# A change to a kernel

A Trainium2 kernel in raw Bass. Each change is traced through the code before it is run; then its result is given, and at the end why.

## The inputs

The reference program's inputs, by name, type and shape:

~~~text
L0_attn_x: float32 [8, 512, 128]
L0_attn_Wq: float32 [128, 128]
L0_attn_bq: float32 [128]
L0_attn_Wdown: float32 [128, 32]
L0_attn_bdown: float32 [32]
L0_attn_Wup: float32 [32, 256]
L0_attn_bup: float32 [256]
L0_attn_Wout: float32 [128, 128]
L0_attn_bout: float32 [128]
L0_ffn_ln1_weight: float32 [128]
L0_ffn_ln1_bias: float32 [128]
L0_ffn_ln2_weight: float32 [128]
L0_ffn_ln2_bias: float32 [128]
L0_ffn_qkv_weight: float32 [192, 128]
L0_ffn_proj_weight: float32 [128, 128]
L0_ffn_router_weight: float32 [128, 8]
L0_ffn_moe_w1: float32 [8, 128, 256]
L0_ffn_moe_w2: float32 [8, 256, 128]
~~~

## The kernel

This version passes the check below. Parts that the changes do not touch are left out, as marked.

~~~python
from contextlib import ExitStack
import numpy as np
import concourse.bass as bass
from concourse import mybir
F32 = mybir.dt.float32
BF16 = mybir.dt.bfloat16
U32 = mybir.dt.uint32
ALU = mybir.AluOpType
ACT = mybir.ActivationFunctionType
AX_X = mybir.AxisListType.X
P = 128
S, T, D = 8, 512, 128
TT = T // P
NT = S * TT
H, HD = 16, 8
LAT = 32
G, QH = 4, 4
GW = (QH + 2) * HD
QKV = G * GW
E, FF, TOPK = 8, 256, 2
FH = FF // P
CAP = int(np.ceil(S * T * TOPK / E * 1.25))
CT = CAP // P
SLOTS = E * CAP
HALVES = NT * E // P
EPS = 1e-5
SCALE = float(1.0 / np.sqrt(np.float32(HD)))
NEG = -3.0e38
TURNS = [(kind, int(h), g) for kind, h in ("z0", "z1", "z2", "x0", "z3", "b0", "x1", "b1", "x2", "x3", "b2", "b3") for g in range(2)]
PIECES = [("qkv", h, j) for h in range(TT) for j in reversed(range(S // 2))]
PIECE_BANK, VALUE_BANK, SUM_BANK = 2, 3, 4
PROJ_GROUPS = [(5, 0, 3), (6, 3, 6), (7, 6, 8)]
PQ = D + E
ZQ = QKV + E
# ... lines 35 to 46 stand in the diff
OUT_AFTER = {0: 1, 2: 2, 3: 3, 6: 4}
POOL_GATES = S - 1
TAIL_BANKS, PE_ROWS = 4, 6
LAST_TURNED, LAST_OUT = (6, 0), (2, 3)
# ... lines 51 to 57 stand in the diff
        def ps(name, shape, dt=F32):
            return ctx.enter_context(nc.psum_tensor(name, shape, dt))
        def sem(name):
            return ctx.enter_context(nc.semaphore(name))
        def room(of, at, *shape):
            n = int(np.prod(shape))
            names = [f"a{k}" for k in range(len(shape))]
            return of[:, at:at + n].rearrange(f"p ({' '.join(names)}) -> p {' '.join(names)}", **dict(zip(names, shape)))
        first = dict(identf=identf, ln1w=ln1w, wqkv=wqkv, ln1b=ln1b, wrouter=wrouter, ln2w=ln2w)
        later = dict(wdown=wdown, bdown=bdown, wq=wq, bq=bq, wupk=wupk, wupv=wupv, wproj=wproj, ln2b=ln2b,
                     wout=wout, bout=bout.rearrange("(o d) -> o d", o=1), ones1=ones1, rev8=rev8, ebase=ebase, dump=dump, tri=tri, allones=allones, earlier=earlier)
        sizes = dict(identf=[P, P], ln1w=[P, 1], ln1b=[P, 1], wqkv=[P, QKV], wdown=[P, LAT], bdown=[LAT, 1], wq=[P, D], bq=[1, D],
                     wupk=[LAT + 1, D], wupv=[LAT + 1, D], wproj=[P, D],
                     ln2w=[P, 1], ln2b=[P, 1], wrouter=[P, E], wout=[P, D], bout=[1, D], ones1=[1, P], rev8=[P, E], ebase=[P, E],
                     dump=[P, TOPK * NT], tri=[P, P], allones=[P, P], earlier=[P, HALVES * NT * E])
        wx = sb("wx", [P, 4, D])
        parts = dict(wq=wx[:, 0, :], wupk=wx[0:LAT + 1, 1, :], wupv=wx[0:LAT + 1, 2, :], bq=wx[0:1, 3, :])
        C = {n: parts[n] if n in parts else sb("c_" + n, sizes[n], BF16 if n in ("tri", "allones", "earlier") else F32) for n in [*first, *later]}
        wz = sb("wz", [P, ZQ])
        keep = sb("keep", [P, 1])
        router = sb("router", [P, 2 * E])
        m33 = sb("m33", [LAT + 1, P])
        eps = sb("eps", [P, 2])
        xn_all = sb("xn_all", [P, TT, S, D])
        rows_all = sb("rows_all", [P, TT * S * ROW])
        block_q = room(rows_all, 0, TT, G, S, QH * HD)
        block_kv = sb("block_kv", [P, TT, S, ZQ - D])
        q_copy = room(block_kv[:].rearrange("p a s c -> p (a s c)"), 0, S, 2 * D)
        z2x = room(rows_all, 0, TT, S, ROW)
        xr = room(rows_all, 0, S, TT, D)
        qkv_h = sb("qkv_h", [P, 3, S, TT * D])
        k_all, v_all = qkv_h[:, 1], qkv_h[:, 2]
# ... lines 90 to 96 stand in the diff
        stat = sb("stat", [P, NT, 6])
        rows_of = "mean spread dev dev_z inv inv_z off off_z dif sq ratio mean2 dev2 inv2 off2".split()
        mom = sb("mom", [P, len(rows_of), NT])
        flat = sb("flat", [P, 8 * CAP])
        zb = room(flat, 0, 2, S, D)
        wpx = room(flat, 10064, PQ)
        zT = room(flat, 2048, 2, S * P)
        bT = room(flat, 4096, S * P)
        block_out = room(flat, 5120, 2, S, D)
        less0, only0 = room(flat, 7168, P), room(flat, 7296, P)
        wqkv_s, router_s = room(flat, 7424, QKV), room(flat, 7616, E)
        spread2, spread2b, wprojT = room(flat, 7680, P), room(flat, 7808, P), room(flat, 7936, P)
        rlog = room(flat, 8064, NT, E)
        rtmp = room(flat, 8320, NT, E)
        xe = room(flat, 0, 2, CT, ROW)
        xeT = room(flat, 2 * CT * ROW, CAP)
        hT = room(flat, 2 * CT * ROW + CAP, FH, CAP)
        ye = room(flat, 2 * CT * ROW + 3 * CAP, 2, CT, D)
        w1_sb = room(flat, 2 * CT * ROW + 5 * CAP, 2, FF)
        w2_sb = room(flat, 2 * CT * ROW + 5 * CAP + 2 * FF, 2, FH, D)
        yg = room(flat, 0, S, TT, TOPK, D)
        aoT = sb("aoT", [P, T])
        def score_pair(s, p):
            return prodA if (s, p) <= (PE_SCORES, 0) else prodC
# ... lines 121 to 125 left out
        def from_key(kind, par, t):
            at = (t * S - t * (t - 1) // 2) * QH * HD
            return room(prod, (2 * kind + par) * 2 * UNIT, 2, UNIT)[:, :, at:at + (S - t) * QH * HD]
        grid = 2 * S * S * QH
        sc = score[:].rearrange("p l m -> p (l m)")[:, 0:grid].rearrange("p (l m t) -> p l m t", l=2, t=S)
        sc2 = [score[:].rearrange("p l m -> p (l m)")[:, (1 + i) * grid:(2 + i) * grid].rearrange("p (l m t) -> p l m t", l=2, t=S) for i in range(2)]
        ssum = [hsum[:, i, :].rearrange("p (l m) -> p l m", l=2) for i in range(2)]
        logit = sb("logit", [P, NT, E])
        best = sb("best", [P, TOPK, NT])
        onehot = room(flat, 2048, TOPK, NT, E)
        place = room(flat, 2560, NT, E)
        kept = room(flat, 2816, NT, E)
        placed = room(flat, 3072, TOPK, NT, E)
        tmp1 = sb("tmp1", [P, NT])
        slot = sb("slot", [P, TOPK, NT])
# ... lines 141 to 148 stand in the diff
        banks = ps("banks", [P, 8 * T])
        bank = [banks[:, i * T:(i + 1) * T] for i in range(8)]
        smax = bank[VALUE_BANK][:, S * G * HD:S * G * HD + 2 * S * QH].rearrange("p (l m) -> p l m", l=2)
        names = """first_in consts_in filled folds_made scaled_made wz_ready wz_kept lat_ready lat_kept wx_ready wx_kept
            router_made turned_w_kept router_ready router_kept wpx_kept
# ... lines 154 to 160 stand in the diff
        W = {n: sem(n) for n in names}
        x_in = [sem(f"x_in{i}") for i in range(TT)]
        w_in, ye_out, y_out = ([sem(f"{n}{i}") for i in range(2)] for n in ("w_in", "ye_out", "y_out"))
# ... lines 164 to 166 left out
        def wait_past(eng, name, count):
            if count > 0:
                eng.wait_ge(W[name] if isinstance(name, str) else name, count)
        n_first, n_consts = 16 * len(first), 16 * len(later)
        chunks = [(i, min(T, CAP - i)) for i in range(0, CAP, T)]
        assert len(chunks) == 3
        PARTS = 3 + 3 * FH + 3
        def mrow(name, h, end=None):
            return mom[:, rows_of.index(name), h * S:(end or h + 1) * S]
        def turn_of(kind, h, g):
            k = TURNS.index((kind, h, g))
            return k + 1, bank[k % 2]
        def piece_of(kind, i, j):
            k = PIECES.index((kind, i, j))
# ... lines 181 to 187 left out
        def block_value(h, par, t):
            return block_kv[:, h, t, 2 * par * 2 * HD:2 * (par + 1) * 2 * HD].rearrange("p (l w) -> p l w", l=2)[:, :, HD:]
        def head_outside(s):
# ... lines 191 to 197 stand in the diff
            return eng.tensor_tensor(dst.rearrange("p (h g d) -> p h g d", h=H, g=H),
                                     (bank[Q_BANK[s]][:, at] if q is None else q).rearrange("p (h d) -> p h d", d=HD).unsqueeze(2).broadcast_to([P, H, H, HD]),
                                     k_all[:, s, at].rearrange("p (g d) -> p g d", d=HD).unsqueeze(1).broadcast_to([P, H, H, HD]), ALU.mult)
        def pv_product(eng, s, a):
            p = score[:, s % 2, a * H * H:(a + 1) * H * H].rearrange("p (h g) -> p h g", g=H)
            v = bank[V_BANK[s]][:, a * D:(a + 1) * D]
            if head_outside(s):
                return eng.tensor_tensor(value_pair(s, a // 2)[:, a % 2, :].rearrange("p (h g d) -> p h g d", g=H, h=H),
                                         p.unsqueeze(3).broadcast_to([P, H, H, HD]),
                                         v.rearrange("p (g d) -> p g d", g=H).unsqueeze(1).broadcast_to([P, H, H, HD]), ALU.mult)
            return eng.tensor_tensor(value_pair(s, a // 2)[:, a % 2, :].rearrange("p (h d g) -> p h d g", g=H, h=H),
                                     p.unsqueeze(2).broadcast_to([P, H, HD, H]),
                                     v.rearrange("p (d g) -> p d g", g=H).unsqueeze(1).broadcast_to([P, H, HD, H]), ALU.mult)
        @block.sync
        def _(sp):
            def load_x(h):
                sp.dma_start(xn_all[:, h], x.rearrange("s (a p) d -> p a s d", p=P)[:, h]).then_inc(x_in[h], 16)
            load_x(0)
            for n, src in first.items():
                sp.dma_start(C[n][:], src).then_inc(W["first_in"], 16)
            for h in range(1, TT):
# ... lines 219 to 231 stand in the diff
            def load_rows(e):
                for q, (at, n) in enumerate(chunks):
                    sp.dma_start(xe[:, e % 2, at // P:(at + n) // P], slots_d[e * CAP + at:e * CAP + at + n, :]
                                 .rearrange("(a p) d -> p a d", p=P)).then_inc(xe_in[3 * (e % 2) + q], 16)
            load_weights(0)
            load_weights(1)
            sp.wait_ge(W["index_done"], 1)
            sp.wait_ge(W["scattered"], 16 * NT * TOPK)
            load_rows(0)
            load_rows(1)
            sp.dma_start(xr, x.rearrange("s (a p) d -> p (s a) d", p=P).rearrange("p (s a) d -> p s a d", a=TT)).then_inc(W["tail_in"], 16)
            for e in range(E - 2):
                sp.wait_ge(W["part_kept"], PARTS * e + 3)
                sp.wait_ge(W["told"], e + 1)
                load_rows(e + 2)
                sp.wait_ge(W["part_ready"], PARTS * (e + 1))
                load_weights(e + 2)
            for par in range(2):
                sp.wait_ge(ye_out[par], 16 * CT * (E // 2))
            for s in range(S):
                sp.dma_start(yg[:, s].rearrange("p a k d -> p a (k d)"),
                             expert_d[1 + s * T * TOPK:1 + (s + 1) * T * TOPK, :].rearrange("(a p k) d -> p a (k d)", p=P, k=TOPK)).then_inc(moe_in[s], 16)
            for s in range(POOL_GATES):
                sp.wait_ge(W["pool_res"], s + 1)
                sp.dma_start(out[s].rearrange("(a p) d -> p a d", p=P), xr[:, s]).then_inc(y_out[s % 2], 16)
            for p in range(2):
                sp.wait_ge(W["res_done"], p + 1)
                sp.dma_start(out[S - 1].rearrange("(a p) d -> p a d", p=P)[:, 2 * p:2 * p + 2], xr[:, S - 1, 2 * p:2 * p + 2]).then_inc(y_out[1], 16)
            sp.wait_ge(y_out[0], 16 * (S // 2))
            sp.wait_ge(y_out[1], 16 * (S // 2 + 1))
# ... lines 262 to 268 stand in the diff
            V.memset(m33[LAT:LAT + 1], 0.0).then_inc(W["filled"], 1)
            V.memset(only0, 0.0)
            dve.wait_ge(W["filled"], 1)
            V.memset(m33[LAT:LAT + 1, 0:1], 1.0)
            V.memset(sc, NEG).then_inc(W["filled"], 1)
            count = {"moments": 0, "route": 0, "own": 0, "q_read": 0, "v_read": 0, "pool_read": 0}
# ... lines 275 to 283 left out
            def spreads(h, end, mean, dev, done):
# ... lines 285 to 292 left out
                V.scalar_tensor_tensor(dev, dif, float(D // 4), sq, ALU.mult, ALU.add).then_inc(W[done], 1)
            def scales(h, end, nth):
                dve.wait_ge(W["dev_done"], nth)
                at = rows_of.index("inv")
# ... lines 297 to 300 left out
                V.scalar_tensor_tensor(mrow("off_z", h, end), mrow("mean", h, end), -1.0, mrow("inv_z", h, end), ALU.mult, ALU.mult).then_inc(W["off_done"], 1)
# ... lines 302 to 313 left out
            def fold():
                dve.wait_ge(W["first_in"], n_first)
                V.tensor_scalar(keep[:], C["identf"][:, 0:1], -1.0, 1.0, ALU.mult, ALU.add)
                V.tensor_copy(only0[:, 0:1], C["ln1b"][:])
                V.tensor_scalar(less0, C["identf"][:], C["identf"][:, 0:1], None, ALU.subtract).then_inc(W["folds_made"], 1)
# ... lines 319 to 332 left out
            def scores_of_unit(u):
# ... lines 334 to 342 left out
                V.tensor_reduce(smax, sc, AX_X, ALU.max).then_inc(W["s_max"], 1)
                dve.wait_ge(W["s_max"], u + 1)
                V.tensor_tensor(sc2[par], sc, smax.unsqueeze(3).broadcast_to([P, 2, S * QH, S]), ALU.subtract).then_inc(W["s_diff"], 1)
            def values_of_unit(u):
# ... lines 347 to 349 left out
                V.tensor_reduce(ssum[par], sc2[par], AX_X, ALU.add).then_inc(W["s_sum"], 1)
# ... lines 351 to 360 left out
            def keep_unit(u):
# ... lines 362 to 366 left out
                for l in range(2):
                    at = (2 * par + l) * QH * HD
# ... lines 369 to 372 left out
            def step(ins):
                link("route", ins)
            by_token = lambda v, h, end: v.rearrange("p (s a) e -> p a s e", a=TT)[:, h:end]
            token_row = lambda v, h, end: v.rearrange("p (s a) -> p a s", a=TT)[:, h:end]
            def residual(h):
                dve.wait_ge(W["piece_kept"], piece_of("qkv", h, 0)[0])
                J = slice(h * S, (h + 1) * S)
                V.tensor_tensor(rlog[:, J], block_kv[:, h, :, QKV - D:], mrow("ratio", h).unsqueeze(2).broadcast_to([P, S, E]), ALU.mult).then_inc(W["row_of_logits"], 1)
# ... lines 381 to 400 left out
            def choices(h, end, nth):
# ... lines 402 to 404 left out
                V.scalar_tensor_tensor(mrow("off2", h, end), mrow("mean2", h, end), -1.0, mrow("inv2", h, end), ALU.mult, ALU.mult).then_inc(W["off2_done"], 1)
# ... lines 406 to 422 left out
                V.tensor_tensor(by_token(mask16[:], h, end), by_token(onehot[:, 0], h, end), by_token(onehot[:, 1], h, end), ALU.add).then_inc(W["mask_done"], 1)
# ... lines 424 to 432 left out
            dve.wait_ge(W["consts_in"], n_consts)
            V.tensor_scalar(ebase1[:], C["ebase"][:], 1.0, None, ALU.add)
            residual(TT - 2)
            spreads(0, TT - 1, "mean2", "dev2", "spread2_done")
# ... lines 437 to 440 left out
            dump = C["dump"][:].rearrange("p (k n) -> p k n", k=TOPK)
            residual(TT - 1)
            spreads(TT - 1, TT, "mean2", "dev2", "spread2_done")
# ... lines 444 to 454 stand in the diff
            step(V.reciprocal(gate[:, 0, :], tmp1[:]))
            V.tensor_copy(z2x[:, :, :, 0], gates[:, 0])
            V.tensor_tensor(z2x[:, :, :, ROW - 2], gates[:, 1], gates[:, 0], ALU.mult)
            dve.wait_ge(W["pos_ready"], 1)
            pos = bank[0][:, 0:NT * E].rearrange("p (n e) -> p n e", e=E)
            flat_ne = lambda v: v.rearrange("p k n e -> p k (n e)")
            step(V.tensor_tensor(place, pos, each(ebase1[:], NT), ALU.add))
# ... lines 462 to 467 stand in the diff
            V.scalar_tensor_tensor(scatter_at[:], slot[:], -1.0, behind, ALU.add, ALU.add).then_inc(W["index_done"], 1)
            def own(ins):
                link("own", ins)
            def pairs(s, p):
                dve.wait_ge(W["q_ready"], s + 1)
                dve.wait_ge(W["k_kept"], s + 1)
                if s in POOL_SCORES and p == 1:
                    n = list(POOL_SCORES).index(s)
                    dve.wait_ge(W["pool_made"], n + 1)
# ... lines 477 to 487 stand in the diff
                link("q_read", m)
                own(V.tensor_reduce(score[:, s % 2, 2 * p * H * H:2 * (p + 1) * H * H], score_pair(s, p).rearrange("p l (m d) -> p (l m) d", d=HD), AX_X, ALU.add))
# ... lines 490 to 503 stand in the diff
                own(V.tensor_reduce(hmax[:, s % 2], src, AX_X, ALU.max))
                V.tensor_tensor(src, src, hmax[:, s % 2].unsqueeze(2).broadcast_to([P, TT * H, H]), ALU.subtract).then_inc(W["row_diff"], 1)
            def totals(s):
                dve.wait_ge(W["row_exp"], s + 1)
                own(V.tensor_reduce(hsum[:, s % 2], rows(score[:, s % 2]), AX_X, ALU.add))
                own(V.reciprocal(hsum[:, s % 2], hsum[:, s % 2]))
            def values(s, p):
                dve.wait_ge(W["v_ready"], s + 1)
                if (s, p) == (0, 1):
                    dve.wait_ge(W["qk_summed"], 1)
# ... lines 514 to 524 left out
            def normalize_last(p):
                at = slice(2 * p * D, 2 * (p + 1) * D)
                V.tensor_tensor(k_all[:, S - 1, at].rearrange("p (m d) -> p m d", d=HD), k_all[:, S - 1, at].rearrange("p (m d) -> p m d", d=HD),
                                hsum[:, (S - 1) % 2, 2 * p * H:2 * (p + 1) * H].unsqueeze(2).broadcast_to([P, 2 * H, HD]), ALU.mult).then_inc(W["ao_done"], 1)
            def normalize(s):
                if s in PE_PV:
                    dve.wait_ge(W["pv_summed"], 2 * PE_PV.index(s) + 2)
                    src = head_bank(s)
                else:
                    src = k_all[:, s]
                V.tensor_tensor(k_all[:, s].rearrange("p (m d) -> p m d", d=HD), src.rearrange("p (m d) -> p m d", d=HD),
                                hsum[:, s % 2].unsqueeze(2).broadcast_to([P, TT * H, HD]), ALU.mult).then_inc(W["ao_done"], 1)
            def row_sum(s):
                dve.wait_ge(moe_in[s], 16)
                n = 2 * (s - PE_ROWS)
                V.tensor_tensor(yg[:, s, :, 0, :], yg[:, s, :, 0, :], yg[:, s, :, 1, :], ALU.add).then_inc(W["row_sum"], 1)
                dve.wait_ge(W["row_sum"], n + 1)
                V.tensor_tensor(yg[:, s, :, 0, :], yg[:, s, :, 0, :], xn_all[:, :, s, :], ALU.add).then_inc(W["row_sum"], 1)
            def gated_last(p):
                at = slice(2 * p * D, 2 * (p + 1) * D)
                dve.wait_ge(W["silu_done"], S)
                dve.wait_ge(W["attn_ready"], S + p)
                V.tensor_tensor(v_all[:, S - 1, at], v_all[:, S - 1, at], bank[LAST_OUT[p]][:, 0:2 * D], ALU.mult).then_inc(W["gate_done"], 1)
                dve.wait_ge(W["gate_done"], p + 1)
                dve.wait_ge(W["tail_in"], 16)
                V.tensor_tensor(xr[:, S - 1, 2 * p:2 * p + 2], xr[:, S - 1, 2 * p:2 * p + 2], v_all[:, S - 1, at].rearrange("p (a d) -> p a d", a=2), ALU.add).then_inc(W["res_done"], 1)
            dve.wait_ge(W["zero_out"], 16 * CT)
            dve.wait_ge(W["zero_rows"], 16 * S)
            pairs(0, 0)
            pairs(0, 1)
            for s in range(S):
                if s < S - 1:
                    differences(s)
# ... lines 558 to 579 left out
        def _(pe):
            M = nc.tensor
# ... lines 582 to 593 left out
            M.matmul(bank[5][:, QKV:ZQ], less0, router_s, start=True, stop=True).then_inc(W["wz_ready"], 1)
# ... lines 595 to 614 left out
            pe.wait_ge(W["consts_in"], n_consts)
            M.matmul(bank[5][0:LAT, 0:D], C["wdown"][:], less0, start=True, stop=True)
            M.transpose(bank[5][:, D:2 * D], C["wproj"][:], C["identf"][:]).then_inc(W["lat_ready"], 1)
# ... lines 618 to 621 left out
            M.matmul(bank[6][:, 2 * D:3 * D], m33[:], C["wupv"][:], start=True, stop=True).then_inc(W["wx_ready"], 1)
# ... lines 623 to 626 left out
            M.matmul(bank[7][:, 2 * E:3 * E], wprojT, router_s, start=True, stop=True).then_inc(W["router_ready"], 1)
# ... lines 628 to 662 left out
            def q_read(s):
                pe.wait_ge(W["q_read"], sum(1 if i in POOL_SCORES else 2 for i in range(s + 1)))
# ... lines 665 to 678 left out
            def project_k(s):
# ... lines 680 to 682 left out
                wait_past(pe, "k_kept", s)
                project_heads(s, bank[OUT_BANK], 1).then_inc(W["k_ready"], 1)
# ... lines 685 to 689 left out
            def project_v(s):
# ... lines 691 to 698 left out
                else:
                    pe.wait_ge(W["tot_kept"], 1)
# ... lines 701 to 729 left out
            pe.wait_ge(W["mask_done"], 2)
# ... lines 731 to 734 left out
            i.then_inc(W["tot_ready"], 1)
            M.matmul(bank[0][:, 0:NT * E], C["tri"][:], mask, start=True, stop=False)
            pe.wait_ge(W["tot_kept"], 1)
# ... lines 738 to 740 left out
            i.then_inc(W["pos_ready"], 1)
            def expert(e):
                par = e % 2
                def free(k):
                    if PARTS * e + k >= BANKS:
                        pe.wait_ge(W["part_kept"], PARTS * e + k - BANKS + 1)
                    return bank[k % BANKS]
                for q in range(3):
                    dst = free(q)
                    pe.wait_ge(xe_in[3 * par + q], 16 * (e // 2 + 1))
                    for a in range(4 * q, min(4 * q + 4, CT)):
                        i = M.transpose(dst[:, (a % 4) * P:(a % 4 + 1) * P], xe[:, par, a, 2:2 + D], C["identf"][:])
                    i.then_inc(W["part_ready"], 1)
                pe.wait_ge(w_in[par], 32 * (e // 2 + 1))
                for f in range(FH):
                    for m, (at, n) in enumerate(chunks):
                        dst = free(3 + 3 * f + m)
                        pe.wait_ge(W["part_kept"], PARTS * e + m + 1)
                        M.matmul(dst[:, 0:n], w1_sb[:, par, f * P:(f + 1) * P], xeT[:, at:at + n],
                                 start=True, stop=True).then_inc(W["part_ready"], 1)
                for q in range(3):
                    dst = free(3 + 3 * FH + q)
                    pe.wait_ge(W["part_kept"], PARTS * e + 3 + 3 * (FH - 1) + q + 1)
                    for a in range(4 * q, min(4 * q + 4, CT)):
                        for f in range(FH):
# ... lines 766 to 776 stand in the diff
                pe.wait_ge(W["pv_made"], 2 * n + p + 1)
                if s < S // 2:
                    wait_past(pe, "ao_done", PE_PV[n - 1] + 1 if n else 0)
                else:
                    q_read(S - 1)
                for g in range(H):
                    i = M.matmul(head_bank(s)[:, 2 * p * D:2 * (p + 1) * D].rearrange("p (a h d) -> p a h d", a=2, h=H), C["identf"][:],
                                 value_pair(s, p).rearrange("p a (h g d) -> p g a h d", g=H, h=H)[:, g], start=(g == 0), stop=(g == H - 1))
                i.then_inc(W["pv_summed"], 1)
            def attention_out(s):
                pe.wait_ge(W["ao_done"], s + 1 if s < S - 2 else S)
                wait_past(pe, "attn_done", s)
                for a in range(TT):
                    i = M.transpose(bank[OUT_BANK][:, a * P:(a + 1) * P], k_all[:, s, a * D:(a + 1) * D], C["identf"][:])
# ... lines 791 to 804 left out
            def last_bias(p):
                M.matmul(bank[LAST_OUT[p]][:, 0:2 * D].rearrange("p (a d) -> p a d", a=2), C["ones1"][:], C["bout"][:].unsqueeze(1).broadcast_to([1, 2, D]), start=True, stop=False)
            def attention_out_last(p):
                pe.wait_ge(W["ao_done"], S + p)
                for a in range(2):
                    i = M.transpose(bank[LAST_TURNED[p]][:, a * P:(a + 1) * P], k_all[:, S - 1, (2 * p + a) * D:(2 * p + a + 1) * D], C["identf"][:])
                i.then_inc(W["ao_ready"], 1)
                pe.wait_ge(W["aoT_done"], S + p)
                for a in range(2):
                    i = M.matmul(bank[LAST_OUT[p]][:, a * D:(a + 1) * D], aoT[:, (2 * p + a) * P:(2 * p + a + 1) * P], C["wout"][:], start=False, stop=(a == 1))
                i.then_inc(W["attn_ready"], 1)
            project_v(1)
            for s in range(1, S):
                project_k(s)
            project_q(2)
# ... lines 820 to 827 stand in the diff
            project_q(4)
            pe.wait_ge(W["row_diff"], PE_SCORES + 1)
            attention_out(0)
            sum_values(1, 0)
            sum_values(1, 1)
            pe.wait_ge(W["index_done"], 1)
            q_read(2)
# ... lines 835 to 852 left out
            pe.wait_ge(W["part_kept"], PARTS * E)
# ... lines 854 to 873 left out
        def _(act):
# ... lines 875 to 888 left out
            def keep_turned(kind, h, g, dst):
                k, src = turn_of(kind, h, g)
                act.wait_ge(W["turned"], k)
                A.copy(dst[:, g * T:(g + 1) * T], src[:]).then_inc(W["turn_kept"], 1)
# ... lines 893 to 897 left out
            def keep_qkv(h, pieces):
                for j in pieces:
                    k, src = piece_of("qkv", h, j)
                    act.wait_ge(W["piece_ready"], k)
                    two = src[:, 0:2 * ZQ].rearrange("p (a c) -> p a c", a=2)
                    A.copy(block_q[:, h, :, 2 * j:2 * j + 2, :].rearrange("p g a c -> p a g c"), two[:, :, 0:D].rearrange("p a (g c) -> p a g c", g=G))
                    A.copy(block_kv[:, h, 2 * j:2 * j + 2, :], two[:, :, D:]).then_inc(W["piece_kept"], 1)
            def keep_normed(h):
                for g in range(2):
                    k, src = turn_of("x", h, g)
                    act.wait_ge(W["turned"], k)
                    A.activation(v_all[:, g * TT:(g + 1) * TT, h * D:(h + 1) * D], src[:].rearrange("p (s d) -> p s d", s=TT), ACT.Identity,
                                 bias=C["identf"][:, 0:1], scale=keep[:]).then_inc(W["turn_kept"], 1)
            def keep_block(h):
                wait_past(act, "proj_ready", 3 * h)
                for g in range(2):
# ... lines 914 to 924 stand in the diff
            def place_values(h):
                act.wait_ge(W["piece_kept"], piece_of("qkv", h, 0)[0])
                wait_past(act, "pv_prod", 2 * h)
                A.copy(bank[VALUE_BANK][:, 0:S * G * HD].rearrange("p (s g d) -> p s g d", s=S, g=G),
                       block_kv[:, h, :, 0:QKV - D].rearrange("p s (g w) -> p s g w", g=G)[:, :, :, HD:]).then_inc(W["v_placed"], 1)
            def exponentials_of_unit(u):
                act.wait_ge(W["s_diff"], u + 1)
                A.activation(sc2[u % 2], sc2[u % 2], ACT.Exp, scale=SCALE).then_inc(W["s_exp"], 1)
            def second_roots(h, end, nth):
                act.wait_ge(W["spread2_done"], nth)
                A.activation(mrow("dev2", h, end), mrow("dev2", h, end), ACT.Sqrt, bias=eps[:, 0:1], scale=1.0 / D).then_inc(W["dev2_done"], 1)
            def rows_of_slots(h):
                act.wait_ge(W["off2_done"], 1 if h < TT - 1 else 2)
                act.wait_ge(W["qk_prod"], 2 * TT * S)
                for s in range(S):
                    i = A.activation(z2x[:, h, s, 2:2 + D], xn_all[:, h, s, :], ACT.Identity, bias=mrow("off2", h)[:, s:s + 1], scale=mrow("inv2", h)[:, s:s + 1])
                i.then_inc(W["z2_done"], 1)
            def first_roots(h, end, nth):
                act.wait_ge(W["spread_done"], nth)
                A.activation(mrow("dev_z", h, end), mrow("spread", h, end), ACT.Sqrt, bias=eps[:, 1:2], scale=(1.0 + EPS) / D)
                A.activation(mrow("dev", h, end), mrow("spread", h, end), ACT.Sqrt, bias=eps[:, 0:1], scale=1.0 / D).then_inc(W["dev_done"], 1)
# ... lines 946 to 949 left out
            A.activation(router_s, C["wrouter"][:], ACT.Copy, scale=C["ln2w"][:]).then_inc(W["scaled_made"], 1)
# ... lines 951 to 954 left out
            A.copy(wz[:, QKV:], bank[5][:, QKV:ZQ]).then_inc(W["wz_kept"], 1)
# ... lines 956 to 969 left out
            act.wait_ge(W["consts_in"], n_consts)
            act.wait_ge(W["lat_ready"], 1)
            A.copy(m33[0:LAT, 1:], bank[5][0:LAT, 1:D])
            A.copy(m33[0:LAT, 0:1], C["bdown"][:]).then_inc(W["lat_kept"], 1)
            A.activation(spread2, C["identf"][:], ACT.Identity, bias=C["ln2w"][:], scale=0.0)
            A.activation(spread2b, C["identf"][:], ACT.Identity, bias=C["ln2b"][:], scale=0.0).then_inc(W["router_made"], 1)
            A.copy(wprojT, bank[5][:, D:2 * D]).then_inc(W["turned_w_kept"], 1)
# ... lines 977 to 980 left out
            A.copy(wx[:, 3, :].rearrange("p (g d) -> p g d", d=HD), three[:, 2].rearrange("p (d g) -> p g d", d=HD)).then_inc(W["wx_kept"], 1)
            act.wait_ge(W["router_ready"], 1)
            A.copy(router[:], bank[7][:, 0:2 * E]).then_inc(W["router_kept"], 1)
            A.copy(wpx[:, D:], bank[7][:, 2 * E:3 * E]).then_inc(W["wpx_kept"], 1)
# ... lines 985 to 1014 left out
            act.wait_ge(W["tot_ready"], 1)
            A.copy(tot16[:], bank[1][:, 0:NT * E]).then_inc(W["tot_kept"], 1)
            act.wait_ge(W["diff_done"], 1)
            A.activation(gate[:, 1, :], tmp1[:], ACT.Exp).then_inc(W["route_exp"], 1)
            def exponentials(s):
                act.wait_ge(W["row_diff"], s + 1)
                A.activation(score[:, s % 2, :], score[:, s % 2, :], ACT.Exp, scale=SCALE).then_inc(W["row_exp"], 1)
            def expert(e):
                par = e % 2
                wait_past(act, "part_ready", PARTS * e)
                for m, (at, n) in enumerate(chunks):
                    act.wait_ge(W["part_ready"], PARTS * e + m + 1)
                    A.activation(xeT[:, at:at + n], bank[m % BANKS][:, 0:n], ACT.Identity, bias=C["ln2b"][:], scale=C["ln2w"][:]).then_inc(W["part_kept"], 1)
                for f in range(FH):
                    for m, (at, n) in enumerate(chunks):
                        k = 3 + 3 * f + m
                        act.wait_ge(W["part_ready"], PARTS * e + k + 1)
                        A.activation(hT[:, f, at:at + n], bank[k % BANKS][:, 0:n], ACT.Gelu_apprx_tanh).then_inc(W["part_kept"], 1)
                if e in EXPONENTIAL_WITHIN:
                    exponentials(EXPONENTIAL_WITHIN[e])
                act.wait_ge(W["gate_known"], e + 1)
                wait_past(act, ye_out[par], 16 * CT * (e // 2))
                for q in range(3):
# ... lines 1038 to 1044 stand in the diff
                wait_past(act, "attn_ready", s)
                A.copy(aoT[:], bank[OUT_BANK]).then_inc(W["aoT_done"], 1)
                act.wait_ge(W["attn_ready"], s + 1)
                A.copy(k_all[:, s, :], bank[OUT_BANK]).then_inc(W["attn_done"], 1)
            def keep_attention_last(p):
                act.wait_ge(W["ao_ready"], S + p)
                act.wait_ge(W["attn_ready"], S - 1)
                A.copy(aoT[:, 2 * p * P:2 * (p + 1) * P], bank[LAST_TURNED[p]][:, 0:2 * P]).then_inc(W["aoT_done"], 1)
# ... lines 1053 to 1086 left out
            keep_attention_last(0)
            gates(S - 1)
            keep_attention_last(1)
# ... lines 1090 to 1095 stand in the diff
                q = block_q[:, h, 2 * par:2 * par + 2].rearrange("p l s (q d) -> p l (s q) d", d=HD)
                for t in reversed(range(S)):
                    pool.wait_ge(W["piece_kept"], piece_of("qkv", h, t // 2)[0])
                    Q.tensor_tensor(from_key(0, par, t).rearrange("p l (m d) -> p l m d", d=HD), q[:, :, t * QH:],
                                    block_key(h, par, t).unsqueeze(2).broadcast_to([P, 2, (S - t) * QH, HD]), ALU.mult).then_inc(W["qk_prod"], 1)
            for u in range(2 * TT):
                key_products(u)
            def score_products(s):
                n = list(POOL_SCORES).index(s)
                pool.wait_ge(W["k_kept"], s + 1)
                pool.wait_ge(W["q_copied"], n + 1)
                wait_past(pool, "pool_read", n)
                for i in range(2):
                    m = qk_product(Q, pool_prod[:, i], s, 2 + i, q_copy[:, s, i * D:(i + 1) * D])
                m.then_inc(W["pool_made"], 1)
            pool.wait_ge(W["zero_out"], 16 * CT)
            pool.wait_ge(W["index_done"], 1)
            for h in range(TT):
                if h == TT // 2:
                    for s in [i for i, after in POOL_SCORES.items() if after < 0]:
                        score_products(s)
                pool.wait_ge(W["z2_done"], h + 1)
                for s in range(S):
                    n = s * TT + h
                    for k, part in enumerate((FIRST, SECOND)):
# ... lines 1121 to 1142 stand in the diff
                if e + 1 < E:
# ... lines 1144 to 1153 stand in the diff
                pool.wait_ge(W["silu_done"], s + 1)
                pool.wait_ge(W["attn_done"], s + 1)
                Q.tensor_tensor(v_all[:, s, :], v_all[:, s, :], k_all[:, s, :], ALU.mult).then_inc(W["pool_gate"], 1)
                pool.wait_ge(W["pool_gate"], s + 1)
                Q.tensor_tensor(xr[:, s], xr[:, s], v_all[:, s, :].rearrange("p (a d) -> p a d", a=TT), ALU.add).then_inc(W["pool_res"], 1)
def kernel(L0_attn_x, L0_attn_Wq, L0_attn_bq, L0_attn_Wdown, L0_attn_bdown, L0_attn_Wup, L0_attn_bup, L0_attn_Wout,
# ... lines 1160 to 1164 left out
    wup = np.concatenate([np.asarray(L0_attn_Wup), np.asarray(L0_attn_bup)[None]]).reshape(LAT + 1, H, 2, HD)
    col = lambda v: np.asarray(v).reshape(-1, 1)
    own = np.ascontiguousarray
# ... lines 1168 to 1172 left out
    arrays = dict(
# ... lines 1174 to 1180 left out
        identf=np.eye(P, dtype=np.float32), ones1=np.ones((1, P), np.float32),
        earlier=own(np.kron(np.triu(np.ones((NT, NT), np.float32), 1), np.eye(E, dtype=np.float32))
                    .reshape(HALVES, P, NT * E).transpose(1, 0, 2)).reshape(P, -1).astype(bf16),
# ... lines 1184 to 1186 left out
        dump=(SLOTS + TOPK * token + np.arange(TOPK)[None, :, None]).reshape(P, -1).astype(np.float32),
# ... lines 1188 to 1194 left out
~~~

## The check

Each version is built for the chip and then run in the instruction-level simulator with its race detector on. The run must end, and the outputs must be finite and agree with the reference within bounds. A version can fail by a data race, a semaphore race, a deadlock, NaN or inf, wrong values, a read of memory that it has not written, or a refusal by the build. The simulator fills memory that was never written with NaN and refuses most reads of bytes that still belong to an earlier tile.

## Change 1, to the kernel above

~~~diff
--- before.py
+++ after.py
@@ -35,12 +35,13 @@
 PE_PV = [0, 1, 2, 6]
 Q_BANK = (2, 3, 2, 5, 3, 5, 3, 5)
 V_BANK = (4, 1, 4, 4, 6, 4, 6, 4)
-PE_SCORES, SCORE_BANK = 1, (0, 7)
+PE_SCORES, SCORE_BANK = 1, 0
 POOL_SCORES = {3: -1, 4: 0, 5: 1, 6: 3}
 BANKS = 3
 HEAD_BANK, LATE_HEAD_BANK, OUT_BANK = 6, 5, 7
 ROW = D + 4
 FIRST, SECOND = slice(0, D + 2), slice(2, ROW)
+FIRST_EMPTY = 3
 EXPONENTIAL_AFTER = {0: 3, 2: 4}
 EXPONENTIAL_WITHIN = {5: 5}
 COPY_AFTER = {0: 5, 2: 6}
@@ -51,7 +52,7 @@
 def build(nc, x, wq, bq, wdown, bdown, wupk, wupv, wout, bout, ln1w, ln1b, ln2w, ln2b,
           wqkv, wproj, wrouter, w1, w2, cos, sin, identf, ones1, tri, allones, rev8, ebase, dump, earlier, out):
     slots_d = nc.dram_tensor("slot_rows", (SLOTS + S * T * TOPK, ROW), F32, kind="Internal").ap()
-    expert_d = nc.dram_tensor("expert_rows", (SLOTS + TOPK * CAP, D), F32, kind="Internal").ap()
+    expert_d = nc.dram_tensor("expert_rows", (SLOTS + TOPK * CAP + FIRST_EMPTY, D), F32, kind="Internal").ap()
     with ExitStack() as ctx:
         def sb(name, shape, dt=F32):
             return ctx.enter_context(nc.sbuf_tensor(name, shape, dt))
@@ -90,7 +91,7 @@
         pool_prod = room(qkv_h[:, 0].rearrange("p s c -> p (s c)"), 0, 2, H * H * HD)
         prod = sb("prod", [P, 6 * H * H * HD])
         prodA, prodB, prodC = (room(prod, i * 2 * H * H * HD, 2, H * H * HD) for i in range(3))
-        zeros = room(prodC[:, 1, :], 0, 1, ROW)
+        empty = room(prodC[:, 1, :], 0, CT, ROW)
         score = sb("score", [P, 2, TT * H * H])
         hmax = sb("hmax", [P, 2, TT * H])
         hsum = sb("hsum", [P, 2, TT * H])
@@ -141,8 +142,7 @@
         other = sb("other", [P, TOPK, NT])
         gate = sb("gate", [P, TOPK, NT])
         ebase1 = sb("ebase1", [P, E])
-        gate_e, to_e, none_e = sb("gate_e", [P, 2, CT]), sb("to_e", [P, 2, CT]), sb("none_e", [P, 2, CT])
-        to_at = sb("to_at", [P, 2, CT], U32)
+        gate_e, to_e, to_at = sb("gate_e", [P, 3, CT]), sb("to_e", [P, 3, CT]), sb("to_at", [P, 3, CT], U32)
         tot16 = sb("tot16", [P, NT * E], BF16)
         mask16 = sb("mask16", [P, NT, E], BF16)
         scatter_at = sb("scatter_at", [P, TOPK, NT], U32)
@@ -154,7 +154,7 @@
             moments spread_done dev_done off_done zb_done zb_part xn_done turned turn_kept piece_ready piece_kept ratio_done
             qk_prod qk_score s_max s_diff s_exp s_sum s_rsum v_placed pv_prod pv_ready unit_kept
             proj_ready h1_done proj_read spread2_done dev2_done off2_done z2_done row_of_logits
-            route diff_done route_exp mask_done tot_ready tot_kept pos_ready index_done zero_done zero_out zero_rows scattered
+            route diff_done route_exp mask_done tot_ready tot_kept pos_ready index_done empty_clear empty_made zero_out zero_rows scattered
             q_ready q_read k_ready k_kept v_ready v_read q_copied pool_made pool_read qk_summed own row_diff row_exp pv_made pv_summed ao_done ao_ready aoT_done attn_ready attn_done
             part_ready part_kept told gate_known to_known
             tail_in tail_sum row_sum silu_done gate_done res_done pool_gate pool_res""".split()
@@ -191,7 +191,7 @@
             return s in PE_PV
         def qk_product(eng, dst, s, a, q=None):
             at = slice(a * D, (a + 1) * D)
-            if s == PE_SCORES:
+            if s == PE_SCORES and a < 2:
                 return eng.tensor_tensor(dst.rearrange("p (d h g) -> p d h g", h=H, g=H),
                                          bank[Q_BANK[s]][:, at].rearrange("p (h d) -> p d h", d=HD).unsqueeze(3).broadcast_to([P, HD, H, H]),
                                          k_all[:, s, at].rearrange("p (d g) -> p d g", d=HD).unsqueeze(2).broadcast_to([P, HD, H, H]), ALU.mult)
@@ -219,13 +219,13 @@
                 load_x(h)
             for n, src in later.items():
                 sp.dma_start(C[n][:], src).then_inc(W["consts_in"], 16)
-            sp.wait_ge(W["zero_done"], 1)
-            for k in range(CT):
-                sp.dma_start(slots_d[k * E * P:(k + 1) * E * P, :].rearrange("(p a) d -> p a d", p=P),
-                             zeros.broadcast_to([P, E, ROW])).then_inc(W["zero_out"], 16)
+            sp.wait_ge(W["empty_made"], 1)
+            for a in range(CT):
+                sp.dma_start(slots_d[0:SLOTS, :].rearrange("(e a p) d -> p a e d", a=CT, p=P)[:, a],
+                             empty[:, a:a + 1, :].broadcast_to([P, E, ROW])).then_inc(W["zero_out"], 16)
             for s in range(S):
                 sp.dma_start(expert_d[1 + s * E * P:1 + (s + 1) * E * P, :].rearrange("(p a) d -> p a d", p=P),
-                             zeros[:, :, 0:D].broadcast_to([P, E, D])).then_inc(W["zero_rows"], 16)
+                             empty[:, 0:1, 2:2 + D].broadcast_to([P, E, D])).then_inc(W["zero_rows"], 16)
             def load_weights(e):
                 sp.dma_start(w1_sb[:, e % 2], w1[e]).then_inc(w_in[e % 2], 16)
                 sp.dma_start(w2_sb[:, e % 2], w2[e].rearrange("(f p) d -> p f d", p=P)).then_inc(w_in[e % 2], 16)
@@ -262,7 +262,6 @@
         @block.vector
         def _(dve):
             V = nc.vector
-            V.memset(zeros, 0.0).then_inc(W["zero_done"], 1)
             V.memset(eps[:, 0:1], EPS)
             V.memset(eps[:, 1:2], EPS * EPS)
             V.memset(zb[:, :, :, 0:1], 1.0)
@@ -444,11 +443,12 @@
             dve.wait_ge(W["spread2_done"], 2)
             centred(TT - 1, TT)
             choices(TT - 1, TT, 2)
+            second = mrow("dev2", 0, TT).rearrange("p (a s) -> p a s", s=S)
+            step(V.scalar_tensor_tensor(second, tmp1[:].rearrange("p (a s) -> p a s", s=S), -2.0 * CAP, token_row(dump[:, 1], 0, TT), ALU.mult, ALU.add))
             V.tensor_tensor(tmp1[:], mrow("sq", 0, TT), mrow("dif", 0, TT), ALU.subtract).then_inc(W["diff_done"], 1)
             dve.wait_ge(W["z2_done"], 1)
             told = [z2x[:, :, :, c].rearrange("p a s -> p a s") for c in (1, ROW - 1)]
-            for k in range(TOPK):
-                i = V.tensor_scalar(told[k], token_row(dump[:, k], 0, TT), float(1 - SLOTS), None, ALU.add)
+            V.tensor_scalar(told[0], token_row(dump[:, 0], 0, TT), float(1 - SLOTS), None, ALU.add)
             dve.wait_ge(W["route_exp"], 1)
             gates = gate[:].rearrange("p k (a s) -> p k a s", s=S)
             step(V.tensor_scalar(tmp1[:], gate[:, 1, :], 1.0, None, ALU.add))
@@ -462,6 +462,7 @@
             step(V.scalar_tensor_tensor(kept, pos, float(CAP), place, ALU.is_lt, ALU.mult))
             step(V.tensor_tensor(flat_ne(placed), flat_ne(onehot), kept.rearrange("p n e -> p (n e)").unsqueeze(1).broadcast_to([P, TOPK, NT * E]), ALU.mult))
             step(V.tensor_reduce(slot[:], placed, AX_X, ALU.add))
+            V.scalar_tensor_tensor(told[1], token_row(slot[:, 1], 0, TT), -2.0, second, ALU.mult, ALU.add)
             step(V.tensor_scalar(other[:], slot[:], 0.0, None, ALU.is_equal))
             step(V.scalar_tensor_tensor(placed[:, 0, 0:TOPK * NT // E].rearrange("p n e -> p (n e)").rearrange("p (k n) -> p k n", k=TOPK), dump, 1.0, other[:], ALU.add, ALU.mult))
             behind = placed[:, 0, 0:TOPK * NT // E].rearrange("p n e -> p (n e)").rearrange("p (k n) -> p k n", k=TOPK)
@@ -477,11 +478,9 @@
                     link("pool_read", V.tensor_reduce(score[:, s % 2, 2 * p * H * H:], pool_prod.rearrange("p l (m d) -> p (l m) d", d=HD), AX_X, ALU.add))
                     return
                 wait_past(dve, "own", count["own"])
-                if s > PE_SCORES:
-                    dve.wait_ge(W["qk_summed"], 2)
                 for i in range(2):
                     m = qk_product(V, score_pair(s, p)[:, i, :], s, 2 * p + i)
-                if s == PE_SCORES:
+                if (s, p) == (PE_SCORES, 0):
                     m.then_inc(W["q_read"], 1)
                     count["q_read"] += 1
                     return
@@ -490,14 +489,14 @@
             rows = lambda v: v.rearrange("p (m g) -> p m g", g=H)
             def differences(s):
                 if s == PE_SCORES:
-                    dve.wait_ge(W["qk_summed"], 2)
                     half = TT * H // 2
-                    for p in range(2):
-                        i = V.tensor_reduce(hmax[:, s % 2, p * half:(p + 1) * half], rows(bank[SCORE_BANK[p]]), AX_X, ALU.max)
+                    parts = [(rows(bank[SCORE_BANK]), slice(0, half)), (rows(score[:, s % 2, half * H:]), slice(half, 2 * half))]
+                    dve.wait_ge(W["qk_summed"], 1)
+                    for src, at in parts:
+                        i = V.tensor_reduce(hmax[:, s % 2, at], src, AX_X, ALU.max)
                     own(i)
-                    for p in range(2):
-                        i = V.tensor_tensor(rows(score[:, s % 2, p * half * H:(p + 1) * half * H]), rows(bank[SCORE_BANK[p]]),
-                                            hmax[:, s % 2, p * half:(p + 1) * half].unsqueeze(2).broadcast_to([P, half, H]), ALU.subtract)
+                    for src, at in parts:
+                        i = V.tensor_tensor(rows(score[:, s % 2, at.start * H:at.stop * H]), src, hmax[:, s % 2, at].unsqueeze(2).broadcast_to([P, half, H]), ALU.subtract)
                     i.then_inc(W["row_diff"], 1)
                     return
                 src = rows(score[:, s % 2])
@@ -766,11 +765,11 @@
                             i = M.matmul(dst[:, (a % 4) * P:(a % 4 + 1) * P], hT[:, f, a * P:(a + 1) * P],
                                          w2_sb[:, par, f, :], start=(f == 0), stop=(f == FH - 1))
                     i.then_inc(W["part_ready"], 1)
-            def sum_scores(p):
-                pe.wait_ge(W["q_read"], 2 * PE_SCORES + p + 1)
+            def sum_scores():
+                pe.wait_ge(W["q_read"], 2 * PE_SCORES + 1)
                 for d in range(HD):
-                    i = M.matmul(bank[SCORE_BANK[p]].rearrange("p (a m) -> p a m", a=2), C["identf"][:],
-                                 score_pair(PE_SCORES, p).rearrange("p a (d m) -> p d a m", d=HD)[:, d], start=(d == 0), stop=(d == HD - 1))
+                    i = M.matmul(bank[SCORE_BANK].rearrange("p (a m) -> p a m", a=2), C["identf"][:],
+                                 score_pair(PE_SCORES, 0).rearrange("p a (d m) -> p d a m", d=HD)[:, d], start=(d == 0), stop=(d == HD - 1))
                 i.then_inc(W["qk_summed"], 1)
             def sum_values(s, p):
                 n = PE_PV.index(s)
@@ -820,8 +819,7 @@
             project_q(3)
             pe.wait_ge(W["index_done"], 1)
             pe.wait_ge(W["k_kept"], S)
-            sum_scores(0)
-            sum_scores(1)
+            sum_scores()
             sum_values(0, 0)
             sum_values(0, 1)
             project_v(2)
@@ -914,11 +912,10 @@
                     keep_turned("b", h, g, bT)
             def keep_k(s):
                 act.wait_ge(W["k_ready"], s + 1)
-                if s == PE_SCORES:
-                    i = A.copy(k_all[:, s, :].rearrange("p (a d g) -> p a g d", a=TT, d=HD), bank[OUT_BANK].rearrange("p (a g d) -> p a g d", a=TT, d=HD))
-                else:
-                    i = A.copy(k_all[:, s, :], bank[OUT_BANK])
-                i.then_inc(W["k_kept"], 1)
+                own = 2 if s == PE_SCORES else 0
+                if own:
+                    A.copy(k_all[:, s, 0:own * D].rearrange("p (a d g) -> p a g d", a=own, d=HD), bank[OUT_BANK][:, 0:own * D].rearrange("p (a g d) -> p a g d", a=own, d=HD))
+                A.copy(k_all[:, s, own * D:], bank[OUT_BANK][:, own * D:]).then_inc(W["k_kept"], 1)
             def copy_q(s):
                 act.wait_ge(W["q_ready"], s + 1)
                 A.copy(q_copy[:, s], bank[Q_BANK[s]][:, 2 * D:]).then_inc(W["q_copied"], 1)
@@ -1038,7 +1035,7 @@
                     k = 3 + 3 * FH + q
                     act.wait_ge(W["part_ready"], PARTS * e + k + 1)
                     for a in range(4 * q, min(4 * q + 4, CT)):
-                        i = A.activation(ye[:, par, a, :], bank[k % BANKS][:, (a % 4) * D:(a % 4 + 1) * D], ACT.Copy, scale=gate_e[:, par, a:a + 1])
+                        i = A.activation(ye[:, par, a, :], bank[k % BANKS][:, (a % 4) * D:(a % 4 + 1) * D], ACT.Copy, scale=gate_e[:, e % 3, a:a + 1])
                     i.then_inc(W["part_kept"], 1)
             def keep_attention(s):
                 act.wait_ge(W["ao_ready"], s + 1)
@@ -1090,6 +1087,10 @@
         @block.gpsimd
         def _(pool):
             Q = nc.gpsimd
+            Q.memset(empty, 0.0).then_inc(W["empty_clear"], 1)
+            pool.wait_ge(W["consts_in"], n_consts)
+            pool.wait_ge(W["empty_clear"], 1)
+            Q.tensor_scalar(empty[:, :, 1], C["dump"][:, 0:CT], float(FIRST_EMPTY), None, ALU.add).then_inc(W["empty_made"], 1)
             def key_products(u):
                 h, par = u // 2, u % 2
                 wait_past(pool, "qk_score", u - 1)
@@ -1121,22 +1122,16 @@
                         Q.indirect_dma_start(slots_d, bass.IndirectOffsetOnAxis(ap=scatter_at[:, k, n:n + 1], axis=0),
                                              z2x[:, h, s, part], None, element_offset=part.start).then_inc(W["scattered"], 16)
             def read_slots(e):
-                par = e % 2
+                par, at = e % 2, e % 3
                 for q in range(3):
                     pool.wait_ge(xe_in[3 * par + q], 16 * (e // 2 + 1))
-                wait_past(pool, "part_kept", PARTS * (e - 1))
-                wait_past(pool, ye_out[par], 16 * CT * (e // 2))
-                Q.tensor_tensor(gate_e[:, par], xe[:, par, :, 0], xe[:, par, :, ROW - 2], ALU.add).then_inc(W["gate_known"], 1)
-                Q.tensor_tensor(to_e[:, par], xe[:, par, :, 1], xe[:, par, :, ROW - 1], ALU.add).then_inc(W["told"], 1)
+                if e >= 3:
+                    pool.wait_ge(W["part_kept"], PARTS * (e - 2))
+                    pool.wait_ge(ye_out[(e - 3) % 2], 16 * CT * ((e - 3) // 2 + 1))
+                Q.tensor_tensor(gate_e[:, at], xe[:, par, :, 0], xe[:, par, :, ROW - 2], ALU.add).then_inc(W["gate_known"], 1)
+                Q.tensor_tensor(to_e[:, at], xe[:, par, :, 1], xe[:, par, :, ROW - 1], ALU.add).then_inc(W["told"], 1)
                 pool.wait_ge(W["told"], e + 1)
-                Q.tensor_scalar(none_e[:, par], to_e[:, par], 0.0, None, ALU.is_equal).then_inc(W["to_known"], 1)
-                pool.wait_ge(W["to_known"], 4 * e + 1)
-                Q.tensor_tensor(none_e[:, par], none_e[:, par], C["dump"][:, par * NT:par * NT + CT], ALU.mult).then_inc(W["to_known"], 1)
-                pool.wait_ge(W["to_known"], 4 * e + 2)
-                Q.tensor_tensor(to_e[:, par], to_e[:, par], none_e[:, par], ALU.add).then_inc(W["to_known"], 1)
-                pool.wait_ge(W["to_known"], 4 * e + 3)
-                Q.tensor_copy(to_at[:, par], to_e[:, par]).then_inc(W["to_known"], 1)
-                pool.wait_ge(W["to_known"], 4 * e + 4)
+                Q.tensor_copy(to_at[:, at], to_e[:, at]).then_inc(W["to_known"], 1)
             pool.wait_ge(W["zero_rows"], 16 * S)
             read_slots(0)
             for e in range(E):
@@ -1144,10 +1139,11 @@
                     read_slots(e + 1)
                 for s in [i for i, after in POOL_SCORES.items() if after == e]:
                     score_products(s)
+                pool.wait_ge(W["to_known"], e + 1)
                 for a in range(CT):
                     if a % 4 == 0:
                         pool.wait_ge(W["part_kept"], PARTS * e + 3 + 3 * FH + a // 4 + 1)
-                    Q.indirect_dma_start(expert_d, bass.IndirectOffsetOnAxis(ap=to_at[:, e % 2, a:a + 1], axis=0),
+                    Q.indirect_dma_start(expert_d, bass.IndirectOffsetOnAxis(ap=to_at[:, e % 3, a:a + 1], axis=0),
                                          ye[:, e % 2, a, :], None).then_inc(ye_out[e % 2], 16)
             pool.wait_ge(W["tail_in"], 16)
             for s in range(POOL_GATES):
~~~

### Trace

1. The diff, in order.
- `SCORE_BANK` becomes 0 (was banks 0 and 7); `FIRST_EMPTY = 3` is new; `expert_d` grows by 3 rows.
- `zeros` becomes `empty`, [P, CT, ROW], in `prodC[:, 1]`.
- `gate_e`, `to_e` and `to_at` get three slots; `none_e` goes.
- Semaphores `empty_clear` and `empty_made` replace `zero_done`.
- `qk_product` and `keep_k` use the d-major layout only for a < 2 of s = 1.
- SP fills `slots_d` per a from `empty`, and fills `expert_d` from its columns 2 onward.
- DVE drops the memset, adds `second` in row `dev2`, and computes `told[1]` from `slot`.
- `pairs`, `differences` and `sum_scores`: only pair (1,0) goes through PE.
- ACT reads `gate_e[:, e % 3]`. Pool builds `empty`; `read_slots` is shortened; scatters use `to_at[:, e % 3]`.

2. Sizes. CAP = 1280, CT = 10, SLOTS = 10240, NT = 32, ROW = 132. `empty` takes 1320 of the 2048 floats of `prodC[:, 1]`, starting at element 10240 of `prod`. Does `from_key` reach it? Its triangle holds 36*32 = 1152 floats; four pairs of two such units end at 9216. UNIT's own line is left out. SBUF growth is small.

3. Who writes `empty` before SP reads it? Pool does the memset (`empty_clear`), waits for `consts_in` and `empty_clear`, then writes column 1 with `.then_inc(W["empty_made"], 1)`. SP issued all `later` loads before it waits for `empty_made`, so no cycle forms. DVE overwrites `prodC[:, 1]` only after `zero_out` >= 160 and `zero_rows` >= 128. The Pool operands are SBUF, [P,10] against [P,10]. Closed.

4. Fill coverage. `(e a p)` with a = 0..9 covers rows 0..10239 once. Row e*1280 + a*128 + p gets column 1 = dump[p, a] + 3. With the n order s*TT + a, token = a*128 + p, so the value is 10243 + 2*pos, pos being the place within the expert. The last is 10243 + 2558 = 12801, below 12803 rows. The zero source, columns 2..129, is all 0.

5. Is the destination number right? A FIRST scatter overwrites columns 0..129 and leaves column 131 at 0, so `to_e` = told[0] = 2*token + 1. A SECOND scatter leaves column 1 = 10243 + 2*pos and adds told[1] = dump1 - 2560*tmp1 - 2*slot. With slot = e*1280 + pos + 1, and tmp1 = 8 - e, the sum is dump1 + 10241 - 20480 = dump1 - 10239 = 2*token + 2. That is the row the old formula gave. Numbers stay far below 2^24. That tmp1 holds 8 - e of the second choice stands in left-out lines; the constants fit it exactly.

6. Ordering of `second` and `told[1]`. `second` goes through `step`, before tmp1 is overwritten. `dev2` was used in `choices` earlier; ACT afterwards uses `off2` and `inv2`. `told[1]` follows `step(... slot ...)` and precedes `index_done` on DVE; `z2_done` >= 1 implies all `qk_prod`, so the room is free. A dropped choice has slot 0 and goes to its own dump row. Closed.

7. Scores of s = 1. `pairs(1,0)` writes prodA and makes `q_read` 3; `sum_scores` waits for 2*1 + 1 = 3 and writes bank 0 after `index_done`. `pairs(1,1)` uses a = 2, 3 in the normal layout, prodC, and reduces to `score[:, 1, 512:1024]`. `keep_k` permutes columns 0..255 only, matching. `differences` waits for `qk_summed` 1, reads bank 0 for rows 0..31 and `score` for rows 32..63. PE waits for `row_diff` 2 later. The removed wait for `qk_summed` 2 guarded PE's read of prodC, which no longer exists. Closed on the printed lines.

8. Three-slot reuse. For e = 3, `read_slots` waits for `part_kept` 12*1 (PARTS = 3 + 6 + 3 = 12) and `ye_out[0]` >= 160, expert 0's ten scatters; expert 2's scatters have not been issued, so the wait is exact. For e = 7: `part_kept` 60 and `ye_out[0]` >= 480, experts 0, 2, 4; expert 6 is still to come. `to_known` >= e + 1 is met by expert e's copy even with e + 1's already made. No cycle appears: expert e + 1's rows need `told` e, given earlier.

9. Where do empty slots go? Old code took `C["dump"][:, par * NT:par * NT + CT]`: even experts even rows, odd experts the odd rows between. Rows were shared only by e and e - 2, whose scatters were ordered by `ye_out[par]`. Now every expert's empty place pos goes to row 10243 + 2*pos. Total assignments are at most 8192 for 10240 slots, about 1024 per 1280, so neighbouring experts normally both have an empty tail, such as pos 1279 to row 12801.

10. Is expert e's scatter ordered after expert e - 1's? For e = 1, Pool runs `read_slots(2)`, which has no `ye_out` wait, then waits for `to_known` 2 and `part_kept` 12 + 9 + a//4 + 1. ACT's `expert(1)` waits for `ye_out[1]` past 0, no wait. Nothing waits for `ye_out[0]` = 160. For e = 4, `read_slots(5)` waits for expert 2's scatters and ACT for expert 2's; expert 3's are not awaited. For e = 7 there is no `read_slots`, and ACT awaits expert 5's. Both DMAs go out from Pool, but the Trainium skill's DMA page says that nothing but the completion semaphore orders two DMAs, the same queue included. Both write 0 to the same row (gate 0), so the values would be right; the write pair is still unordered.

11. Weighing. Arithmetic, layouts, bounds and semaphore counts hold. The finding is two unordered writes of `expert_d` rows from 10243 up by adjacent experts, beginning with experts 0 and 1. It depends on the detector resolving indirect destinations by row; the long gap between experts or identical zeros could hide it. The forecast is a data race, with a pass as the alternative.

Verdict before the run: it fails with a data race (chance of passing: 39 in 100).

### Result

The version failed with a data race.

~~~text
RaceCondition: Single-core race (core 0)
WRITE(expert_rows) without proper synchronization with prior op WRITE(expert_rows) that updates ye_out0 to 112, but this WRITE only waited on ye_out0 >= 0. Both are SDMA packets (numbered per (queue, engine) ring, over the whole run, in the order their producers registered them): prior is packet #70 on SWDGE queue 0 (qPoolDynamic) engine 8; current is packet #80 on SWDGE queue 0 (qPoolDynamic) engine 8: same ring (engine 8), but no packet from #70 up to (not including) #80 carries DMB or WB, and a bit on the later packet itself orders nothing before it. Remedy: DMB or WB on the earlier packet  [cut]
Prior Instruction I-3464 :  PL DMACopy out=[dt.float32@expert_rows_set:[[128, 12803], [1, 128]]] in=[dt.float32@flat_set+7248:[[10240, 128], [1, 128]], dt.uint32@to_at_set+6:[[30, 128], [1, 1]], R[Pool_last_index_3462]] queue=qPoolDynamic mode=Copy oob_is_err=True cce_op=AluOpType.bypass single_packet=False ant_dge_precooked=False  update:S[ye_out0]+=16
Current Instruction I-3510 :  PL DMACopy out=[dt.float32@expert_rows_set:[[128, 12803], [1, 128]]] in=[dt.float32@flat_set+8528:[[10240, 128], [1, 128]], dt.uint32@to_at_set+16:[[30, 128], [1, 1]], R[Pool_last_index_3508]] queue=qPoolDynamic mode=Copy oob_is_err=True cce_op=AluOpType.bypass single_packet=False ant_dge_precooked=False  update:S[ye_out1]+=16
~~~

## Trying a fix

Step 10 found this. The prior WRITE is expert 0's scatter a = 6 (`to_at` offset 6, `ye_out0` to 112); the current one is expert 1's a = 6 (offset 16), which waited for `ye_out0` >= 0. Each expert's scatters need the previous expert's full count.

~~~diff
--- before.py
+++ after.py
@@ -1141,4 +1141,5 @@
                     score_products(s)
                 pool.wait_ge(W["to_known"], e + 1)
+                wait_past(pool, ye_out[(e + 1) % 2], 16 * CT * ((e + 1) // 2))
                 for a in range(CT):
                     if a % 4 == 0:
~~~

Expert 1 waits for `ye_out[0]` >= 160, expert 2 for `ye_out[1]` >= 160, expert 7 for `ye_out[0]` >= 640: each is exactly the preceding expert's total. Earlier experts follow by Pool's order, and those scatters are already issued, so no cycle arises. Addresses and memory stay unchanged. The remaining risk is a second fault, in the left-out `tmp1` lines or the changed scores, hidden by this early stop. Chance of passing: 82 in 100.

The patched version passed the check.

The run confirms that full-count waits between neighbouring experts close the pair, and no second fault shows; the patched version was not run on a chip. The patch cures the fault and keeps every part of the change. It gives up some overlap: expert e's first scatter now waits for all ten of expert e - 1, although rows of real tokens are distinct and only the empty places share rows.

## Why change 1 failed

The rule that decides is the one from the Trainium skill's DMA page that step 10 cites: the completion semaphore orders two DMAs, one queue does not.

Before the change, neighbouring experts had separate dump rows, even and odd. Experts of one parity were chained by `wait_past(pool, ye_out[par], 16 * CT * (e // 2))`.

Only the checker objects: both writes carry gate 0, and `yg` reads rows 1 to 8192 only (chip not run).

The trace in hindsight. The forecast was right, and step 10 decided it. Step 9 found the shared rows but says of the old code "Rows were shared only by e and e - 2". All experts of one parity shared them, 0, 2, 4 and 6 for instance, chained by waits on `ye_out[par]`. Step 11's doubts are settled: the detector resolved the rows, and neither the gap nor equal zeros hid the pair. The collision was reported at a = 6, places 768 to 895. Step 2 rested on the left-out UNIT line and step 5 on the left-out contents of `tmp1`; the patched version passed with both unchanged.

To carry over. When per-parity dump rows for a scatter are replaced by rows shared by all trips, check that each trip's scatter is ordered after the full completion count of every earlier trip that can name the same row, for example by a wait, its own or an earlier one on the issuing engine, even if both write zeros that nobody reads.
